# A change to a kernel

A Trainium2 kernel in raw Bass. Each change is traced through the code before it is run; then its result is given, and at the end why.

## The inputs

From the reference program:

~~~python
kernel_name = 'mk_gps_d1_gnn_r8_e2eb9b'
~~~

The reference program's inputs, by name, type and shape:

~~~text
x: float32 [6250, 256]
src: int32 [106250]
dst: int32 [106250]
edge_attr_64: float32 [106250, 64]
L0_gnn_u: float32 [64, 128]
L0_gnn_W1: float32 [448, 512]
L0_gnn_b1: float32 [512]
L0_gnn_W2: float32 [512, 256]
L0_gnn_b2: float32 [256]
L0_mix_Wq: float32 [4, 256, 256]
L0_mix_Wk: float32 [4, 256, 256]
L0_mix_Wv: float32 [4, 256, 256]
L0_mix_Wo: float32 [4, 256, 256]
L0_mix_bo: float32 [4, 256]
L0_mix_ln1_g: float32 [4, 256]
L0_mix_ln1_b: float32 [4, 256]
L0_mix_W1: float32 [4, 256, 1024]
L0_mix_b1: float32 [4, 1024]
L0_mix_W2: float32 [4, 1024, 256]
L0_mix_b2: float32 [4, 256]
L0_mix_ln2_g: float32 [4, 256]
L0_mix_ln2_b: float32 [4, 256]
L0_ffn_router_w: float32 [32, 256]
L0_ffn_router_b: float32 [32]
L0_ffn_W1: float32 [32, 256, 64]
L0_ffn_b1: float32 [32, 64]
L0_ffn_W2: float32 [32, 64, 256]
L0_ffn_b2: float32 [32, 256]
~~~

## The kernel

This version passes the check below. Parts that the changes do not touch are left out, as marked.

~~~python
from contextlib import ExitStack
import concourse.bass as bass
from concourse import mybir
F32 = mybir.dt.float32
F32R = mybir.dt.float32r
I32 = mybir.dt.int32
U16 = mybir.dt.uint16
BF16 = mybir.dt.bfloat16
U32 = mybir.dt.uint32
ALU = mybir.AluOpType
ACT = mybir.ActivationFunctionType
AX = mybir.AxisListType.X
P = 125
TILES = 50
D = 256
KC = D // 128
# ... lines 17 to 19 left out
GT = PAIR * P
# ... lines 21 to 33 left out
ESEGS = ETILES + TILES - 1
CH = 17
CHUNKS = ECOL // CH
GH = 512
GHC = GH // 128
GLOB = 128
EXP = 32
EXP_PART = 4
IDLE_SCATTER = 48
IDLE_SEGMENT = 1
EH = 64
YROW = D + 4
# ... lines 46 to 52 stand in the diff
RSQRT_MAGIC = float(0x5f3759df)
RND = 8388608.0
ROWS_LN = LAYERS * KC
NROW = 4 * ROWS_LN + LAYERS * FC + GHC + 1
NCONST = 10 + 128 // DH
SCALE = DH ** -0.25
SORT_AT = (2, 15)
SPARE = ETILES * SEG - EDGES
SPARE_P = SPARE // 2
XPIECE = 25
BLOCK_FIRST = (0, 4, 8, 12, 16, 20, 23)
BLOCK_LAST = (3, 7, 11, 15, 19, 22, 24)
# ... lines 65 to 84 left out
def build(nc, x, src, edge_attr, u, gW1, gb1, gW2, gb2, Wq, Wk, Wv, Wo, bo, ln1_g, ln1_b, mW1, mb1, mW2, mb2,
# ... lines 86 to 88 left out
    queries = [nc.dram_tensor(f"queries{i}", (N, D), F32, kind="Internal").ap() for i in range(2)]
    x_rows = x.rearrange("(p t) d -> p t d", t=TILES)
    query_rows = [q.rearrange("(p t) d -> p t d", t=TILES) for q in queries]
    edge_rows = edge_attr.rearrange("(p c) a -> p c a", c=ECOL)
    ctx = ExitStack()
    with ctx:
        def sb(name, shape, dt=F32, where=None):
            return (where or ctx).enter_context(nc.sbuf_tensor(name, shape, dt))
        def both(name, shape, where=None):
            return [sb(f"{name}_{n}", shape, F32R, where) for n in ("hi", "lo")]
        bank = [ctx.enter_context(nc.psum_tensor(f"bank{i}", [128, 512], F32)) for i in range(8)]
        PT, PQ, PQT, PM, PH0, PH1, PY, PS = bank
        PK, PMQ, PG, PGL = PQ, PM, PS, PY
        PH = [PH0, PH1]
        SEG_BANK = [PK, PG]
        ZS_BANK, O_BANK = [PT, PQ, PQT], [PH0, PH1, PY]
        res = sb("res", [P, TILES, YROW])
        ident = sb("ident", [128, 128])
        ones = sb("ones", [128, 128])
        tri = sb("tri", [128, 128])
        cols = sb("cols", [128, NROW])
        iota_node = sb("iota_node", [128, P])
        iota_seg = sb("iota_seg", [128, ESEGS])
        iota_part = sb("iota_part", [128, 1])
        ekind = sb("ekind", [128, ESEGS])
        ekind_i = sb("ekind_i", [1, ESEGS], I32)
        efirst_i = sb("efirst_i", [1, ESEGS], I32)
        segtmp = sb("segtmp", [1, ESEGS])
        xst = sb("xst", [P, TILES, 2])
        cnt = sb("cnt", [P, TILES])
        tot = sb("tot", [P, TILES])
# ... lines 120 to 145 left out
        h2 = sb("h2", [128, KC, GT], F32, layers)
# ... lines 147 to 177 left out
        w1 = both("w1", [128, KC, FF], layers)
        w2 = both("w2", [128, FC, D], layers)
        graph_raw = ExitStack()
        raw_g1 = sb("raw_g1", [128, 3, GH], F32, graph_raw)
        raw_gu = sb("raw_gu", [128, GH], F32, graph_raw)
# ... lines 183 to 197 left out
        h1 = both("h1", [128, KC, GT], layers)
        qT = sb("qT", [128, KC, GT], F32, layers)
        qin = sb("qin", [P, PAIR, D], F32, layers)
        hid = [sb(f"hid{i}", [128, 2, GT], F32, layers) for i in range(2)]
        hidh = [both(f"hidh{i}", [128, 2, GT], layers) for i in range(2)]
# ... lines 203 to 220 left out
        g1 = both("g1", [128, 3, GH], gnn)
        g2 = both("g2", [128, GHC, D], gnn)
        gnn.close()
        experts = ExitStack()
        fmask = sb("fmask", [P, TILES, EXP], F32, experts)
        fprod = sb("fprod", [P, TILES, EXP], F32, experts)
        fpos = sb("fpos", [P, TILES], F32, experts)
        fpos_i = sb("fpos_i", [P, TILES], I32, experts)
        fexp = sb("fexp", [P, TILES], F32, experts)
        fkind = sb("fkind", [128, FSEGS], F32, experts)
        fkind_i = sb("fkind_i", [1, FSEGS], I32, experts)
# ... lines 232 to 240 stand in the diff
        experts.close()
        weights_place = sb("weights_place", [128, 2 * (3 * GH + GHC * D) + 2 * PAIR * D + TILES * (2 * EA + 2) - PAIR * D])
# ... lines 243 to 249 stand in the diff
        g1col = sb("g1col", [128, GHC])
        tail_half = sb("tail_half", [P, PAIR])
        asum = sb("asum", [P, PAIR, EA])
        an = sb("an", [P, PAIR, 2 * EA])
        crec = sb("crec", [P, 2, PAIR, 1])
        gbn = sb("gbn", [P, PAIR, 6])
        gmv = sb("gmv", [P, PAIR, 2])
        gve = sb("gve", [P, PAIR])
        logit = sb("logit", [P, PAIR, EXP])
        best = sb("best", [P, PAIR, 8])
        besti = sb("besti", [P, PAIR, 8], U32)
        chosen = sb("chosen", [P, PAIR, EXP])
        before_j = sb("before_j", [P, 2, PAIR, EXP])
        rank_j = sb("rank_j", [P, PAIR, EXP])
# ... lines 264 to 270 stand in the diff
        xn = staged[:, 0:PAIR * D].rearrange("p (j d) -> p j d", j=PAIR)
        rw_in = staged[0:EXP, PAIR * D:PAIR * D + D]
        fb1_r = staged[0:EXP, PAIR * D + D:PAIR * D + D + EH]
        def sems(names):
            return [ctx.enter_context(nc.semaphore(n)) for n in names.split()]
        src_loaded, rows_loaded, w_mix, w_1, w_2, w_b2 = sems("src_loaded rows_loaded w_mix w_1 w_2 w_b2")
        X_LOADED = [ctx.enter_context(nc.semaphore(f"x_loaded{i}")) for i in range(TILES // XPIECE)]
        gw_raw, gw_hi, gw_lo, rw_raw, f_w, attr0, attr1 = sems("gw_raw gw_hi gw_lo rw_raw f_w attr0 attr1")
        consts, cols_T, cols_ready = sems("consts cols_T cols_ready")
        v_step, p_step = sems("v_step p_step")
        r_cnt, sort_pe = sems("r_cnt sort_pe")
# ... lines 282 to 299 left out
        gcol_pe, gcol_ready, n_in0, n_in1, n_xn, n_an, n_T = sems("gcol_pe gcol_ready n_in0 n_in1 n_xn n_an n_T")
        n_hi, n_lo, n_H, n_relu, n_hhi, n_hlo, n_Y, n_x, n_y = sems("n_hi n_lo n_H n_relu n_hhi n_hlo n_Y n_x n_y")
        n_ve, n_root, n_sh = sems("n_ve n_root n_sh")
        n_z, n_zT, n_zTs, n_log, n_top, rw_T, rw_ready = sems("n_z n_zT n_zTs n_log n_top rw_T rw_ready")
        F_IN = [ctx.enter_context(nc.semaphore(f"f_in{i}")) for i in range(YIN)]
        f_bias, f_ones, f_scat, f_z = sems("f_bias f_ones f_scat f_z")
        f_T, f_zT, f_w1, f_h, f_hTs, f_o = sems("f_T f_zT f_w1 f_h f_hTs f_o")
# ... lines 307 to 309 left out
        def mm(o, left, right, start, stop):
            return nc.tensor.matmul(o, left, right, start=start, stop=stop, skip_group_check=True)
        def mm3(o, left, right, start, stop):
            (lh, ll), (rh, rl) = left, right
            mm(o, lh, rh, start, False)
            mm(o, lh, rl, False, False)
            return mm(o, ll, rh, False, stop)
# ... lines 317 to 322 left out
        def at(halves, *where):
            return [h[where] for h in halves]
# ... lines 325 to 327 left out
        def segments(eng, depth, body):
            def step(q, r, live):
                body(live, lambda d: (YIN * q + (r - d), (r - d) % YIN, q if r >= d else q - 1,
                                      (r - d) % OUTS, YIN // OUTS * q + (r - d) // OUTS))
            for r in range(YIN):
                step(0, r, lambda d, r=r: d <= r)
            with eng.Fori(1, FSEGS // YIN) as q:
                for r in range(YIN):
                    step(q, r, lambda d: True)
            for r in range(depth):
                step(FSEGS // YIN, r, lambda d, r=r: d > r)
# ... lines 339 to 378 left out
        def chunks(b, k=KC, n=GT):
            return b[:, 0:k * n].rearrange("p (k n) -> p k n", k=k)
        def pair(t, g, n=D):
            return t[:, bass.ds(g * PAIR, PAIR), 0:n]
# ... lines 383 to 386 left out
        def f32(ap):
            return ap.bitcast(F32)
        def seg_turns(t):
            return range(SEG_STEP * t, SEG_STEP * (t + 1)) if 0 <= t < GROUPS else ()
        def load_segment(eng, n):
            first = eng.value_load(efirst_i[0:1, n:n + 1], min_val=0, max_val=(ETILES - 1) * SEG)
# ... lines 393 to 395 left out
            eng.dma_start(rows_in[n % RIN][:, :, :],
                          edges_sorted[bass.ds(first, SEG), :].rearrange("(p r) c -> p r c", r=SEGR)).then_inc(S_IN[n % RIN], 16)
# ... lines 398 to 409 left out
        def _(sp):
            sp.dma_start(src_i[:, :], src.rearrange("(p c) -> p c", c=ECOL)).then_inc(src_loaded, 16)
            for i in range(TILES // XPIECE):
                w = slice(i * XPIECE, (i + 1) * XPIECE)
# ... lines 414 to 521 left out
            def load_experts(part):
                if part == 0:
                    sp.dma_start(fw2[EH:EH + 1, :], fb2.rearrange("(a e) h -> a (e h)", a=1)).then_inc(f_w, 16)
                e = slice(part * EXP_PART, (part + 1) * EXP_PART)
                for k in range(KC):
                    sp.dma_start(fw1[:, k, part * EXP_PART * EH:(part + 1) * EXP_PART * EH].rearrange("p (e h) -> p e h", h=EH),
                                 fW1[e, k * 128:(k + 1) * 128, :].rearrange("e p h -> p e h")).then_inc(f_w, 16)
                sp.dma_start(fw2[0:EH, part * EXP_PART * D:(part + 1) * EXP_PART * D].rearrange("p (e h) -> p e h", h=D),
# ... lines 530 to 538 left out
            for n in range(FSEGS):
                first = sp.value_load(ffirst_i[0:1, n:n + 1], min_val=0, max_val=N - P)
                if n >= YIN:
                    sp.wait_ge(f_row, n - YIN + 1)
                    sp.wait_ge(f_idx, 2 * (n - YIN + 1))
                sp.dma_start(yin[n % YIN][:, :], tokens_sorted[bass.ds(first, P), :]).then_inc(F_IN[n % YIN], 16)
        @block_.gpsimd
        def _(pool):
            nc.gpsimd.memset(ones[:, :], 1.0).then_inc(consts, 1)
# ... lines 548 to 554 left out
            nc.gpsimd.affine_select(out=ident[:, :], in_=ones[:, :], compare_op=ALU.is_equal, fill=0.0,
                                    base=0, pattern=[[-1, 128]], channel_multiplier=1).then_inc(consts, 1)
            nc.gpsimd.affine_select(out=tri[:, :], in_=ones[:, :], compare_op=ALU.is_gt, fill=0.0,
# ... lines 558 to 583 left out
            def scatter(span):
                for i in range(*span):
# ... lines 586 to 593 left out
                    nc.gpsimd.indirect_dma_start(
                        out=edges_sorted, out_offset=bass.IndirectOffsetOnAxis(ap=pos_i[:, i:i + 1], axis=0),
                        in_=stage[:, slot, j, :], in_offset=None).then_inc(SCATTERED[slot], 16)
            def seg_low(n):
# ... lines 598 to 604 left out
                nc.gpsimd.tensor_tensor(kb[:, n % 4, :], rows_in[n % RIN][:, :, EA], ekind[:, n:n + 1].to_broadcast((128, SEGR)),
                                        ALU.subtract).then_inc(s_kb, 1)
# ... lines 607 to 609 left out
                nc.gpsimd.tensor_tensor(ehl[n % 4][:, :, EA + 2:2 * EA + 2], rows_in[n % RIN][:, :, 0:EA],
                                        f32(ehl[n % 4][:, :, 0:EA]), ALU.subtract).then_inc(s_lo, 1)
# ... lines 612 to 650 left out
            for t in range(TILES):
                nc.gpsimd.indirect_dma_start(
                    out=tokens_sorted, out_offset=bass.IndirectOffsetOnAxis(ap=fpos_i[:, t:t + 1], axis=0),
# ... lines 654 to 657 left out
            for n in range(FSEGS):
                pool.wait_ge(f_row, n + 1)
                pool.wait_ge(f_idx, 2 * n + 2)
                nc.gpsimd.indirect_dma_start(
                    out=out, out_offset=bass.IndirectOffsetOnAxis(ap=oidx[n % OUTS][:, :], axis=0),
                    in_=orow[n % OUTS][:, :], in_offset=None, bounds_check=N - 1, oob_is_err=False).then_inc(F_OUT[n % OUTS], 16)
            for slot in range(OUTS):
                pool.wait_ge(F_OUT[slot], 16 * (FSEGS // OUTS))
        @block_.scalar
        def _(act):
# ... lines 668 to 671 left out
            nc.scalar.copy(cols[:, :], PS[:, 0:NROW]).then_inc(cols_ready, 1)
# ... lines 673 to 679 left out
            def gelu(l, g, c):
# ... lines 681 to 686 left out
                for j in range(2):
                    a = nc.scalar.activation(hid[c % 2][:, j, :], chunks(PH[c % 2])[:, j, :], ACT.Gelu,
# ... lines 689 to 693 left out
                nc.scalar.copy(hidh[c % 2][0][:, :, :], hid[c % 2][:, :, :]).then_inc(f_hi, 1)
            def copy_queries(l, g):
# ... lines 696 to 699 left out
                nc.scalar.copy(qT[:, :, :], chunks(PQT)).then_inc(q_copied, 1)
            def attention_high(l, g):
# ... lines 702 to 705 left out
                nc.scalar.copy(h1[0][:, :, :], chunks(PT)).then_inc(a_hi, 1)
            def key_affine(l, g):
# ... lines 708 to 712 left out
                for k in range(KC):
                    a = ident_act(h2[:, k, :], chunks(PT)[:, k, :], scale=gcol(LN1_G, l, k), bias=gcol(LN1_B, l, k))
                a.then_inc(k_h, 1)
            def copy_keys(l, g):
# ... lines 717 to 720 left out
                nc.scalar.copy(kr[m % KR][:, :, :], paired(PK)).then_inc(k_copied, 1)
# ... lines 722 to 728 left out
            def copy_max(l, b):
                act.wait_ge(m_bc, block(l, b) + 1)
                act.wait_ge(g_sub, nth(l, BLOCK_FIRST[b]))
                nc.scalar.copy(mbc[:, :], PK[0:P, D:2 * D]).then_inc(m_copied, 1)
# ... lines 733 to 743 left out
            def down_high(l):
# ... lines 745 to 747 left out
                nc.scalar.copy(w2[0][:, :, :], raw[:, :].rearrange("p (k n) -> p k n", k=FC)).then_inc(w2_hi, 1)
            def warm_gelu():
                nc.scalar.activation(gelu_warm[:, 1:2], gelu_warm[:, 0:1], ACT.Gelu)
            def seg_hi(n):
# ... lines 752 to 757 left out
                nc.scalar.copy(ehl[n % 4][:, :, 0:EA], rows_in[n % RIN][:, :, 0:EA]).then_inc(s_hi, 1)
# ... lines 759 to 832 left out
            nc.scalar.copy(g1[0][:, 0:2, :], raw_g1[:, 0:2, :]).then_inc(gw_hi, 1)
            nc.scalar.copy(g1[0][:, 2, :], raw_g1[:, 2, :]).then_inc(gw_hi, 1)
# ... lines 835 to 841 left out
            def graph_high(g):
                act.wait_ge(n_T, g + 1)
                act.wait_ge(n_H, 2 * g)
                nc.scalar.copy(cT[0][:, 0:2, :], chunks(PT)).then_inc(n_hi, 1)
                nc.scalar.copy(cT[0][:, 2, :], PS[:, 0:GT]).then_inc(n_hi, 1)
            def graph_relu(g, c):
                act.wait_ge(n_H, 2 * g + c + 1)
                if g:
                    act.wait_ge(n_hlo, 2 * (g - 1) + c + 1)
                for j in range(2):
                    a = nc.scalar.activation(ghid[c][:, j, :], chunks(PH[c])[:, j, :], ACT.Relu,
                                             bias=g1col[:, 2 * c + j:2 * c + j + 1])
# ... lines 854 to 862 stand in the diff
                for j in range(PAIR):
                    row = res[:, PAIR * g + j, :]
                    a = ident_act(zt[:, j, :], row[:, 0:D], scale=row[:, D:D + 1], bias=row[:, D + 1:D + 2])
                a.then_inc(n_z, 1)
            def route_copy(g):
                act.wait_ge(n_zT, g + 1)
                act.wait_ge(n_log, g)
                nc.scalar.copy(zT[:, :, :], chunks(PQ)).then_inc(n_zTs, 1)
            graph_input(0)
            nc.scalar.copy(g2[0][:, :, :], raw_g2[:, :, :]).then_inc(gw_hi, 1)
            act.wait_ge(rw_T, 1)
            nc.scalar.copy(rwT[:, :, :], chunks(PQ, KC, EXP)).then_inc(rw_ready, 1)
            nc.scalar.copy(fb1T[:, :], PQ[0:EH, KC * EXP:(KC + 1) * EXP]).then_inc(rw_ready, 1)
            for i in range(1, GROUPS + 6):
# ... lines 877 to 879 left out
                    graph_relu(i - 2, 0)
                if live(5):
                    route_copy(i - 5)
                if live(2):
                    graph_hidden_high(i - 2, 0)
                    graph_relu(i - 2, 1)
                if live(1):
                    graph_high(i - 1)
                if live(2):
                    graph_hidden_high(i - 2, 1)
                if live(0):
# ... lines 891 to 917 stand in the diff
            def moments(st, t):
                nc.vector.bn_stats(st[:, t, :], res_row(t)).then_inc(v_step, 1)
                steps[0] += 1
            steps = [0]
            def step_(instruction):
                instruction.then_inc(v_step, 1)
                steps[0] += 1
            def stepped():
                dve.wait_ge(v_step, steps[0])
            def variance(st, w):
                two_mean, half_diff, m2, diff2, var_sum, var = (w[:, r, :] for r in range(6))
                stepped()
                step_(nc.vector.tensor_tensor(two_mean, st[:, :, 1], st[:, :, 4], ALU.add))
                step_(nc.vector.tensor_tensor(half_diff, st[:, :, 1], st[:, :, 4], ALU.subtract))
# ... lines 932 to 957 left out
            def segment_tables(nk, width, segs, kind, kind_int, first_int, turn, o):
# ... lines 959 to 972 left out
                nc.vector.tensor_tensor(segtmp[:, 0:segs], iota_seg[0:1, 0:segs], kind[0:1, 0:segs], ALU.subtract).then_inc(sort_dve, 1)
# ... lines 974 to 976 left out
            def kind_mask(i):
                if i >= KINDS + MASKS:
                    dve.wait_ge(e_acc, 2 * (i - KINDS - MASKS + 1))
                elif i >= MASKS:
                    dve.wait_ge(e_rank, i - MASKS + 1)
                nc.vector.tensor_scalar(kmask[i % MASKS][:, :], kind16[:, :], float(i % KINDS), None, ALU.is_equal).then_inc(e_mask, 1)
            def kind_place(b):
                for h in range(2):
                    part = slice(h * HALF, (h + 1) * HALF)
# ... lines 986 to 988 left out
            def first_ranks():
                one = ones[0:BOTH, 0:1].to_broadcast((BOTH, HALF))
                dve.wait_ge(sort_pe, 1)
                nc.vector.tensor_tensor_scan(first_rank[:, 0:HALF], one, PH0[0:BOTH, 0:HALF], 0.0, ALU.mult, ALU.add).then_inc(sort_dve, 1)
                dve.wait_ge(e_rank, KINDS)
                dve.wait_ge(sort_dve, 1)
                nc.vector.tensor_tensor_scan(first_rank[:, HALF:ECOL], one, PH1[0:BOTH, 0:HALF], first_rank[:, HALF - 1:HALF],
# ... lines 996 to 999 left out
                for h in range(2):
                    part = slice(h * HALF, (h + 1) * HALF)
                    nc.vector.tensor_tensor(first_rank[:, part], first_rank[:, part], PH[h][0:BOTH, 0:HALF], ALU.subtract).then_inc(sort_dve, 1)
                dve.wait_ge(sort_dve, 5)
                dve.wait_ge(sort_pe, 2)
                step_(nc.vector.tensor_copy(kcol[0:UPPER, 4:5], PY[0:UPPER, 130:131]))
                step_(nc.vector.tensor_scalar(kcol[UPPER:BOTH, 4:5], PY[UPPER:BOTH, 130:131], -float(EDGES), None, ALU.add))
# ... lines 1007 to 1014 left out
                nc.vector.tensor_tensor(column[UPPER:BOTH, :], first_rank[UPPER:BOTH, :], scr[1][UPPER:BOTH, :], ALU.subtract).then_inc(sort_dve, 1)
            dve.wait_ge(consts, NCONST)
            nc.vector.tensor_copy(tri16[:, :], tri[:, :]).then_inc(e_mask, 1)
            nc.vector.tensor_tensor(row16[:, :], ident[0:BOTH, 0:KINDS], ident[0:BOTH, UPPER:BOTH], ALU.add).then_inc(e_mask, 1)
# ... lines 1019 to 1068 left out
            def normalise(o, g, mv, r):
                for j in range(PAIR):
                    a = nc.vector.tensor_scalar(o[:, j, :], res_row(PAIR * g + j), mv[:, j, 0:1], r[:, j:j + 1], ALU.subtract, ALU.mult)
# ... lines 1072 to 1085 left out
            def attention_low(l, g):
                dve.wait_ge(a_hi, nth(l, g) + 1)
                nc.vector.tensor_tensor(h1[1][:, :, :], chunks(PT), f32(h1[0][:, :, :]), ALU.subtract).then_inc(a_lo, 1)
# ... lines 1089 to 1097 left out
            def hidden_low(l, g, c):
                dve.wait_ge(f_hi, 4 * nth(l, g) + c + 1)
                nc.vector.tensor_tensor(hidh[c % 2][1][:, :, :], hid[c % 2][:, :, :], f32(hidh[c % 2][0][:, :, :]),
                                        ALU.subtract).then_inc(f_lo, 1)
            def forward_residual(l, g):
# ... lines 1103 to 1105 left out
                nc.vector.tensor_tensor(pair(res, g), pair(res, g), paired(PY), ALU.add).then_inc(f_res, 1)
# ... lines 1107 to 1132 left out
            def block_max(l, b):
# ... lines 1134 to 1140 left out
                if b == 0:
                    step_(nc.vector.tensor_reduce(now, chunks(PK, KC, P), AX, ALU.max))
                    stepped()
                else:
                    before = mrun[:, 1 - b % 2, :]
                    step_(nc.vector.tensor_reduce(mnew[:, :], chunks(PK, KC, P), AX, ALU.max))
# ... lines 1147 to 1151 left out
                for k in range(KC):
                    a = nc.vector.tensor_scalar(dg[:, k, :], ident[:, :], now[:, k:k + 1], None, ALU.mult)
                a.then_inc(m_diag, 1)
                if b > 0:
                    if n > 1:
                        dve.wait_ge(m_scale, (BLOCKS - 1) * l + b - 1)
                    nc.vector.tensor_tensor(fd[:, :], before, now, ALU.subtract).then_inc(m_fall, 1)
            def subtract_max(l, g):
# ... lines 1160 to 1164 left out
                nc.vector.tensor_tensor(ek[m % 2][:, :, :], kr[m % KR][:, :, :], mbc[:, :].unsqueeze(1).to_broadcast((P, PAIR, D)),
                                        ALU.subtract).then_inc(g_sub, 1)
# ... lines 1167 to 1169 left out
            def add_block(l, b):
# ... lines 1171 to 1173 left out
                if b == 0:
                    nc.vector.tensor_copy(esacc[:, :], PQT[:, 500:504:2])
                    nc.vector.tensor_copy(acc[:, :, :], chunks(PG, KC, D)).then_inc(g_acc, 1)
# ... lines 1177 to 1180 left out
                for k in range(KC):
                    f = fexp_k[:, b % 2, k:k + 1]
                    nc.vector.scalar_tensor_tensor(out=esacc[:, k:k + 1], in0=esacc[:, k:k + 1], scalar=f,
                                                   in1=PQT[:, 500 + 2 * k:501 + 2 * k], op0=ALU.mult, op1=ALU.add)
                for k in range(KC):
                    f = fexp_k[:, b % 2, k:k + 1]
                    a = nc.vector.scalar_tensor_tensor(out=acc[:, k, :], in0=acc[:, k, :], scalar=f, in1=chunks(o, KC, D)[:, k, :],
# ... lines 1188 to 1190 left out
            def softmax_queries(l, g):
# ... lines 1192 to 1198 left out
                nc.vector.tensor_tensor(qd[:, :, :].rearrange(heads, d=DH), q3,
                                        qstat[:, 0, :].unsqueeze(2).to_broadcast((P, PAIR * HEADS, DH)),
                                        ALU.subtract).then_inc(s_sub, 1)
# ... lines 1202 to 1213 left out
            def up_low(l, k):
                if k == 0:
                    dve.wait_ge(w1_hi, l + 1)
                a = nc.vector.scalar_tensor_tensor(out=w1[1][:, k, :], in0=raw[:, k * FF:(k + 1) * FF], scalar=gcol(LN2_G, l, k),
                                                   in1=f32(w1[0][:, k, :]), op0=ALU.mult, op1=ALU.subtract)
                if k == KC - 1:
                    a.then_inc(w1_lo, 1)
            def up_bias(l):
# ... lines 1222 to 1225 left out
                nc.vector.tensor_tensor(b1p[:, :], PH0[:, 0:2 * FC:2], cols[:, r:r + FC], ALU.add).then_inc(b1_ready, 1)
            def down_low(l):
                dve.wait_ge(w2_hi, l + 1)
                nc.vector.tensor_tensor(w2[1][:, :, :], raw[:, :].rearrange("p (k n) -> p k n", k=FC), f32(w2[0][:, :, :]),
                                        ALU.subtract).then_inc(w2_lo, 1)
            def context(l):
# ... lines 1232 to 1238 left out
                for k in range(KC):
                    a = nc.vector.tensor_scalar(gn[:, k, :], chunks(PT, KC, D)[:, k, :], gcol(LN1_G, l, k), gcol(LN1_B, l, k),
# ... lines 1241 to 1245 left out
                nc.vector.tensor_tensor(ct[:, :, :], chunks(PH1, KC, 128), blockmask[:, :].unsqueeze(1).to_broadcast((128, KC, 128)),
# ... lines 1247 to 1250 left out
                nc.vector.scalar_tensor_tensor(out=mmat[:, :, :], in0=bo_b[:, :].unsqueeze(1).to_broadcast((128, KC, D)),
                                               scalar=1.0 / HEADS, in1=chunks(PY, KC, D), op0=ALU.mult, op1=ALU.add).then_inc(c_ready, 1)
            def seg_tiles(n, count):
                _, tiles = nc.values_load_multi_w_load_instructions(
                    ekind_i[0:1, n:n + count], engines=[mybir.EngineType.DVE], min_val=0, max_val=TILES - 1)
                return tiles
            def seg_add(n, tile):
                o = agg[:, bass.ds(tile, 1), :].rearrange("p a c -> p (a c)")
# ... lines 1259 to 1287 left out
            def key_step(t):
# ... lines 1289 to 1304 left out
                if t == TABLES_AT:
                    segment_tables(KINDS, SEG, ESEGS, ekind, ekind_i, efirst_i, 0, PY)
# ... lines 1307 to 1401 left out
            nc.vector.tensor_tensor(g1[1][:, 0:2, :], raw_g1[:, 0:2, :], f32(g1[0][:, 0:2, :]), ALU.subtract).then_inc(gw_lo, 1)
            nc.vector.tensor_tensor(g1[1][:, 2, :], raw_g1[:, 2, :], f32(g1[0][:, 2, :]), ALU.subtract).then_inc(gw_lo, 1)
            dve.wait_ge(gcol_pe, 1)
            nc.vector.tensor_tensor(g1col[:, :], PM[:, 0:2 * GHC:2], cols[:, NROW - 1 - GHC:NROW - 1], ALU.add).then_inc(gcol_ready, 1)
# ... lines 1406 to 1412 left out
                stepped()
                step_(nc.vector.reciprocal(crec[:, 1, :, :], crec[:, 0, :, :]))
            def graph_means(g):
                stepped()
                dve.wait_ge(n_T, g)
                twice = (P, PAIR, 2, EA)
                nc.vector.tensor_tensor(an[:, :, :].rearrange("p j (r a) -> p j r a", r=2), asum[:, :, :].unsqueeze(2).to_broadcast(twice),
                                        crec[:, 1, :, :].unsqueeze(3).to_broadcast(twice), ALU.mult).then_inc(n_an, 1)
            def graph_low(g):
                dve.wait_ge(n_hi, 2 * g + 2)
                nc.vector.tensor_tensor(cT[1][:, 0:2, :], chunks(PT), f32(cT[0][:, 0:2, :]), ALU.subtract).then_inc(n_lo, 1)
# ... lines 1424 to 1430 stand in the diff
                nc.vector.tensor_tensor(pair(res, g), pair(res, g), paired(PY), ALU.add).then_inc(n_y, 1)
                dve.wait_ge(n_y, g + 1)
                if g:
                    dve.wait_ge(n_sh, g)
                stepped()
                for j in range(PAIR):
                    step_(nc.vector.bn_stats(gbn[:, j, :], res_row(PAIR * g + j)))
                stepped()
                for j in range(PAIR):
                    step_(nc.vector.bn_aggr(gmv[:, j, :], gbn[:, j, :]))
                stepped()
# ... lines 1442 to 1446 left out
            def route_logits(g):
# ... lines 1448 to 1450 left out
                nc.vector.tensor_tensor(logit[:, :, :], PM[0:P, 0:PAIR * EXP].rearrange("p (j e) -> p j e", j=PAIR),
# ... lines 1452 to 1482 left out
            nc.vector.tensor_tensor(g2[1][:, :, :], raw_g2[:, :, :], f32(g2[0][:, :, :]), ALU.subtract).then_inc(gw_lo, 1)
# ... lines 1484 to 1516 left out
            nc.vector.tensor_copy(tot[:, 0:EXP], PS[0:P, 64:64 + EXP]).then_inc(sort_dve, 1)
            dve.wait_ge(sort_dve, SORT_AT[1] + 1)
            nc.vector.tensor_tensor_scan(totinc[:, 0:EXP], ones[0:P, 0:EXP], tot[:, 0:EXP], 0.0, ALU.mult, ALU.add).then_inc(sort_dve, 1)
            dve.wait_ge(sort_dve, SORT_AT[1] + 2)
            nc.vector.tensor_tensor(base[:, 0:EXP], totinc[:, 0:EXP], tot[:, 0:EXP], ALU.subtract).then_inc(sort_dve, 1)
            dve.wait_ge(sort_dve, SORT_AT[1] + 3)
            nc.vector.tensor_tensor(base[:, 0:EXP], base[:, 0:EXP], PS[0:P, 0:EXP], ALU.add).then_inc(sort_dve, 1)
            nc.vector.tensor_copy(kcol[0:EXP, 0:1], PS[0:EXP, 128:129]).then_inc(sort_dve, 1)
            dve.wait_ge(sort_dve, SORT_AT[1] + 4)
            stepped()
            step_(nc.vector.tensor_tensor(fprod[:, :, :], fmask[:, :, :], by_tile(base[:, 0:EXP]), ALU.mult))
            stepped()
            step_(nc.vector.tensor_reduce(fpos[:, :], fprod[:, :, :], AX, ALU.add))
# ... lines 1530 to 1546 stand in the diff
                    nc.vector.tensor_scalar(omiss[:, :], y[:, D + 3:D + 4], fkind[0:P, n:n + 1], float(4 * N),
                                            ALU.not_equal, ALU.mult).then_inc(f_idx, 1)
                    dve.wait_ge(f_idx, 2 * n + 1)
                    dve.wait_ge(F_OUT[n % OUTS], 16 * (n // OUTS))
                    nc.vector.tensor_tensor(oidx[n % OUTS][:, :], omiss[:, :], y[:, D + 2:D + 3], ALU.add).then_inc(f_idx, 1)
                    dve.wait_ge(f_o, n + 1)
                    nc.vector.scalar_tensor_tensor(out=orow[n % OUTS][:, :], in0=O_BANK[n % 3][0:P, 0:D], scalar=0.0, in1=y[:, 0:D],
                                                   op0=ALU.max, op1=ALU.add).then_inc(f_row, 1)
        @block_.tensor
        def _(pe):
            def transposes(o, i, n, k=KC):
                for j in range(PAIR):
                    for c in range(k):
                        a = nc.tensor.transpose(o[0:128, c, j * n:(j + 1) * n], i[:, j, c * 128:(c + 1) * 128], ident[0:n, 0:n])
                return a
            pe.wait_ge(consts, NCONST)
            def count_edges(k):
                pe.wait_ge(e_mask, SELECTORS + k + 1)
                for h in range(2):
                    a = mm(PH[h][0:BOTH, 0:HALF], count16[0:P, KINDS - 1 - k:KINDS - 1 - k + BOTH],
# ... lines 1567 to 1570 left out
            def edge_starts():
                pe.wait_ge(sort_dve, 5)
                mm(PY[0:BOTH, 130:131], tri[0:BOTH, 0:BOTH], kcol[:, 0:1], True, True).then_inc(sort_pe, 1)
            def edge_table():
                pe.wait_ge(sort_dve, SORT_AT[0] + 10)
                mm(PY[:, 0:ESEGS], ones[0:KINDS, :], cmp[0:KINDS, 0:ESEGS], True, True).then_inc(sort_pe, 1)
            def rank_edges(b):
# ... lines 1578 to 1580 left out
                for h in range(2):
                    part = slice(h * HALF, (h + 1) * HALF)
                    if b:
                        pe.wait_ge(e_acc, 2 * (b - 1) + h + 1)
                    mm(PH[h][0:P, 0:HALF], tri16[0:P, 0:P], kmask[(KINDS + b) % MASKS][:, part], True, False)
                    mm(PH[h][0:P, 0:HALF], row16[:, b:b + 1].to_broadcast((BOTH, P)), column[:, part], False, True).then_inc(e_rank, 1)
            def transpose_queries(l, g):
# ... lines 1588 to 1592 left out
                transposes(chunks(PQT), qin, P).then_inc(q_T, 1)
            def attend(l, g):
# ... lines 1595 to 1600 left out
                for j in range(PAIR):
                    for k in range(KC):
                        a = mm(PMQ[0:P, j * D:(j + 1) * D], qT[:, k, j * P:(j + 1) * P], mmat[:, k, :], k == 0, k == KC - 1)
                a.then_inc(a_prod, 1)
            def attention_transpose(l, g):
# ... lines 1606 to 1610 left out
                transposes(chunks(PT), xh1, P).then_inc(a_xT, 1)
            def up(l, g, c):
# ... lines 1613 to 1620 left out
                for m in range(2):
                    for k in range(KC):
                        a = mm3(chunks(PH[c % 2])[:, m, :], at(w1, slice(None), k, slice((2 * c + m) * 128, (2 * c + m + 1) * 128)),
                                at(h1, slice(None), k, slice(None)), k == 0, k == KC - 1)
                a.then_inc(f_up, 1)
            def down(l, g, c):
# ... lines 1627 to 1633 left out
                for m in range(2):
                    for j in range(PAIR):
                        a = mm3(PY[0:P, j * D:(j + 1) * D], at(hidh[c % 2], slice(None), m, slice(j * P, (j + 1) * P)),
                                at(w2, slice(None), 2 * c + m, slice(None)),
                                c == 0 and m == 0 and j == 0, c == FC // 2 - 1 and m == 1)
                a.then_inc(f_dn, 1)
            def key_transpose(l, g):
# ... lines 1641 to 1646 left out
                transposes(chunks(PT), xh2[m % XR], P).then_inc(k_xT, 1)
            def keys(l, g):
# ... lines 1649 to 1656 left out
                for j in range(PAIR):
                    for k in range(KC):
                        a = mm(PK[0:P, j * D:(j + 1) * D], h2[:, k, j * P:(j + 1) * P], wqk[:, k, 0:D], k == 0, k == KC - 1)
                a.then_inc(k_prod, 1)
            def queries_of(l, g):
# ... lines 1662 to 1666 left out
                for j in range(PAIR):
                    for k in range(KC):
                        a = mm(PMQ[0:P, j * D:(j + 1) * D], h2[:, k, j * P:(j + 1) * P], wqk[:, k, D:2 * D], k == 0, k == KC - 1)
                a.then_inc(s_prod, 1)
            def max_transpose(l, b):
                pe.wait_ge(m_pair, block(l, b) + 1)
                for k in range(KC):
                    a = nc.tensor.transpose(PK[:, k * P:(k + 1) * P], km[:, k * 128:(k + 1) * 128], ident[0:P, 0:P])
                a.then_inc(m_T, 1)
            def max_broadcast(l, b):
                pe.wait_ge(m_diag, block(l, b) + 1)
                mm(PK[0:P, D:2 * D], ones[:, 0:P], dg[:, :, :].rearrange("p k n -> p (k n)"), True, True).then_inc(m_bc, 1)
            def weigh(l, g):
# ... lines 1680 to 1685 left out
                elif first_of_block(g) and block(l, b):
                    pe.wait_ge(g_acc, block(l, b))
                for j in range(PAIR):
                    for h in range(KC):
                        a = mm(o[:, h * D:(h + 1) * D], ek[m % 2][:, j, h * 128:(h + 1) * 128], xh2[m % XR][:, j, :],
                               first_of_block(g) and j == 0 and h == 0, False)
                a.then_inc(g_prod, 1)
            def sum_transpose(l, b, after):
# ... lines 1694 to 1698 left out
                for h in range(KC):
                    for j in range(PAIR):
                        a = mm(PQT[:, 500 + 2 * h:502 + 2 * h], es[:, j, h * 128:(h + 1) * 128], ones[0:P, 0:2], j == 0, j == PAIR - 1)
                a.then_inc(g_sumT, 1)
            def up_bias(l, part):
# ... lines 1704 to 1708 left out
                for c in part:
                    for k in range(KC):
                        a = mm(PH0[:, 2 * c:2 * c + 1], raw[:, k * FF + c * 128:k * FF + (c + 1) * 128], gcol(LN2_B, l, k), k == 0, k == KC - 1)
                a.then_inc(b1_pe, 1)
            def context(l):
                pe.wait_ge(c_scaled, l + 1)
                for h in range(KC):
                    for k in range(KC):
                        a = nc.tensor.transpose(PT[:, k * D + h * 128:k * D + (h + 1) * 128], acc[:, h, k * 128:(k + 1) * 128], ident[:, :])
# ... lines 1718 to 1721 left out
                for h in range(KC):
                    for k in range(KC):
                        a = mm(PH1[:, h * 128:(h + 1) * 128], raw_vo[:, 0, k, h * 128:(h + 1) * 128],
# ... lines 1725 to 1728 left out
                for h in range(KC):
                    a = mm(PY[:, h * D:(h + 1) * D], ct[:, h, :], raw_vo[:, 1, h, :], True, True)
                a.then_inc(c_out, 1)
            def segment(n):
# ... lines 1733 to 1738 left out
                for j in range(SEGR):
                    a = mm(SEG_BANK[n % 2][0:P, 0:2 * EA + 2], oh[n % 4][:, j, :], ehl[n % 4][:, j, :], j == 0, j == SEGR - 1)
# ... lines 1741 to 1847 left out
            nc.tensor.transpose(PS[:, 0:NROW], colrows[:, :], ident[0:NROW, 0:NROW]).then_inc(cols_T, 1)
# ... lines 1849 to 1851 left out
            def graph_transpose(g):
# ... lines 1853 to 1855 left out
                transposes(chunks(PT), xn, P)
                for j in range(PAIR):
                    a = nc.tensor.transpose(PS[:, j * P:(j + 1) * P], an[:, j, :], ident[0:P, 0:P])
                a.then_inc(n_T, 1)
            def graph_up(g, c):
                pe.wait_ge(n_lo, 2 * g + 2)
                if g == 0:
                    pe.wait_ge(gw_lo, 2)
# ... lines 1864 to 1866 left out
                for m in range(2):
                    hc = slice((2 * c + m) * 128, (2 * c + m + 1) * 128)
                    for k in range(KC):
                        mm3(chunks(PH[c])[:, m, :], at(g1, slice(None), k, hc), at(cT, slice(None), k, slice(None)), k == 0, False)
                    for half in range(2):
                        a = mm(chunks(PH[c])[:, m, :], g1[half][:, 2, hc], cT[0][:, 2, :], False, half == 1)
                a.then_inc(n_H, 1)
            def graph_down(g, c):
                if g == 0:
                    pe.wait_ge(gw_lo, 3)
                if c == 0:
                    pe.wait_ge(n_y, g)
# ... lines 1879 to 1885 stand in the diff
                pe.wait_ge(n_z, g + 1)
                pe.wait_ge(n_zTs, g)
                pe.wait_ge(rw_ready, 2)
                transposes(chunks(PQ), zt, P).then_inc(n_zT, 1)
            def route_logits(g):
                pe.wait_ge(n_zTs, g + 1)
                pe.wait_ge(n_top, g)
                for j in range(PAIR):
                    for k in range(KC):
                        a = mm(PM[0:P, j * EXP:(j + 1) * EXP], zT[:, k, j * P:(j + 1) * P], rwT[:, k, :], k == 0, k == KC - 1)
                a.then_inc(n_log, 1)
            pe.wait_ge(s_add, ESEGS)
            pe.wait_ge(gw_raw, 80)
            for c in range(GHC):
                a = mm(PM[:, 2 * c:2 * c + 1], raw_gu[:, c * 128:(c + 1) * 128], cols[:, NROW - 1:NROW], True, True)
            a.then_inc(gcol_pe, 1)
            graph_transpose(0)
            pe.wait_ge(rw_raw, 48)
            for k in range(KC):
                nc.tensor.transpose(PQ[:, k * EXP:(k + 1) * EXP], rw_in[:, k * 128:(k + 1) * 128], ident[0:EXP, 0:EXP])
            nc.tensor.transpose(PQ[0:EH, KC * EXP:(KC + 1) * EXP], fb1_r, ident[0:EXP, 0:EXP]).then_inc(rw_T, 1)
# ... lines 1907 to 1917 left out
                if live(1):
                    graph_transpose(i - 1)
                if live(3):
                    graph_down(i - 3, 0)
                    graph_down(i - 3, 1)
            pe.wait_ge(r_cnt, 1)
            mm(PS[0:P, 0:EXP], tri[0:P, 0:P], cnt[:, 0:EXP], True, True)
            mm(PS[0:P, 64:64 + EXP], ones[0:P, 0:P], cnt[:, 0:EXP], True, True)
            mm(PS[0:EXP, 128:130], cnt[:, 0:EXP], ones[0:P, 0:2], True, True).then_inc(sort_pe, 1)
            pe.wait_ge(sort_dve, SORT_AT[1] + 5)
            mm(PS[0:EXP, 130:131], tri[0:EXP, 0:EXP], kcol[0:EXP, 0:1], True, True).then_inc(sort_pe, 1)
# ... lines 1929 to 1935 stand in the diff
                mm(PS[:, 256:256 + 128], ident[:, :], ones[:, :], True, True)
            pe.wait_ge(f_ones, 3)
# ... lines 1938 to 1959 stand in the diff
                    pe.wait_ge(f_z, n + 1)
                    if n >= 3:
                        pe.wait_ge(f_zT, n - 2)
                    for k in range(KC):
                        a = nc.tensor.transpose(ZS_BANK[n % 3][:, k * P:(k + 1) * P], zs[n % 2][:, k * 128:(k + 1) * 128], ident[0:P, 0:P])
                    a.then_inc(f_T, 1)
                for _ in range(IDLE_SEGMENT):
                    idle_product()
    return nc
INPUTS = ["x", "src", "edge_attr_64", "L0_gnn_u", "L0_gnn_W1", "L0_gnn_b1", "L0_gnn_W2", "L0_gnn_b2", "L0_mix_Wq", "L0_mix_Wk",
          "L0_mix_Wv", "L0_mix_Wo", "L0_mix_bo", "L0_mix_ln1_g", "L0_mix_ln1_b", "L0_mix_W1", "L0_mix_b1", "L0_mix_W2",
          "L0_mix_b2", "L0_mix_ln2_g", "L0_mix_ln2_b", "L0_ffn_router_w", "L0_ffn_router_b", "L0_ffn_W1", "L0_ffn_b1",
          "L0_ffn_W2", "L0_ffn_b2"]
def kernel(**inputs):
    import numpy as np
    import concourse.bacc as bacc
    from concourse.bass_utils import run_bass_kernel_spmd
    nc = bacc.Bacc("TRN2", target_bir_lowering=False, num_devices=1)
    arrays, args = {}, []
# ... lines 1979 to 1986 left out
~~~

## The check

Each version is built for the chip and then run in the instruction-level simulator with its race detector on. The run must end, and the outputs must be finite and agree with the reference within bounds. A version can fail by a data race, a semaphore race, a deadlock, NaN or inf, wrong values, a read of memory that it has not written, or a refusal by the build. The simulator fills memory that was never written with NaN and refuses most reads of bytes that still belong to an earlier tile.

## Change 1, to the kernel above

~~~diff
--- before.py
+++ after.py
@@ -46,7 +46,7 @@
 FSEGS = TILES + EXP - 1
 RIN = 6
 SEG_STEP = 6
-YIN = 9
+YIN = 12
 OUTS = 3
 LOADED_GAP = 9472
 EPS = 1e-5
@@ -232,9 +232,9 @@
         ffirst_i = sb("ffirst_i", [1, FSEGS], I32, experts)
         yin = [sb(f"yin{i}", [P, YROW], F32, experts) for i in range(YIN)]
         zs = [sb(f"zs{i}", [P, D], F32, experts) for i in range(2)]
-        zsT = [sb(f"zsT{i}", [128, KC, P], F32, experts) for i in range(2)]
+        zsT = [sb(f"zsT{i}", [128, KC, P], F32, experts) for i in range(3)]
         w1s = [sb(f"w1s{i}", [128, KC, EH], F32, experts) for i in range(3)]
-        hsT = [sb(f"hsT{i}", [EH + 1, P], F32, experts) for i in range(2)]
+        hsT = [sb(f"hsT{i}", [EH + 1, P], F32, experts) for i in range(3)]
         orow = [sb(f"orow{i}", [P, D], F32, experts) for i in range(OUTS)]
         omiss = sb("omiss", [P, 1], F32, experts)
         oidx = [sb(f"oidx{i}", [P, 1], I32, experts) for i in range(OUTS)]
@@ -243,7 +243,8 @@
         fw1 = sb("fw1", [128, KC, EXP * EH])
         loaded_place = sb("loaded_place", [128, LOADED_GAP // 4])
         fw2 = sb("fw2", [EH + 1, EXP * D])
-        raw_place = sb("raw_place", [128, 4 * GH + 16])
+        odd_place = [both(f"ghh_odd{i}", [128, 2, GT]) for i in range(2)]
+        raw_end = sb("raw_end", [128, 64])
         rb_b = sb("rb_b", [P, EXP])
         rwT = sb("rwT", [128, KC, EXP])
         fb1T = sb("fb1T", [EH, EXP])
@@ -264,7 +265,7 @@
         frank = sb("frank", [P, TILES])
         cT = both("cT", [128, 3, GT])
         ghid = [sb(f"ghid{i}", [128, 2, GT]) for i in range(2)]
-        ghh = [both(f"ghh{i}", [128, 2, GT]) for i in range(2)]
+        ghh = [[both(f"ghh{i}", [128, 2, GT]) for i in range(2)], odd_place]
         zt = sb("zt", [P, PAIR, D])
         zT = sb("zT", [128, KC, GT])
         staged = stage.rearrange("p s c r -> p (s c r)")
@@ -854,9 +855,12 @@
                 a.then_inc(n_relu, 1)
             def graph_hidden_high(g, c):
                 act.wait_ge(n_relu, 2 * g + c + 1)
-                if g:
-                    act.wait_ge(n_Y, 2 * (g - 1) + c + 1)
-                nc.scalar.copy(ghh[c][0][:, :, :], ghid[c][:, :, :]).then_inc(n_hhi, 1)
+                if g >= 2:
+                    act.wait_ge(n_Y, 2 * (g - 2) + c + 1)
+                elif g == 1:
+                    act.wait_ge(gw_lo, 2)
+                    act.wait_ge(gcol_pe, 1)
+                nc.scalar.copy(ghh[g % 2][c][0][:, :, :], ghid[c][:, :, :]).then_inc(n_hhi, 1)
             def route_input(g):
                 act.wait_ge(n_sh, g + 1)
                 act.wait_ge(n_zT, g)
@@ -891,27 +895,29 @@
                     graph_input(i)
                 if live(4):
                     route_input(i - 4)
-            act.wait_ge(f_bias, 2)
+            act.wait_ge(f_bias, 3)
             act.wait_ge(r_table, 2)
             act.wait_ge(f_w, 16 * (3 * (EXP // EXP_PART) + 1))
             experts_of = {}
-            for i in range(FSEGS + 2):
+            for i in range(FSEGS + 3):
                 if i < FSEGS:
-                    e = experts_of[i] = act.value_load(fkind_i[0:1, i:i + 1], min_val=0, max_val=EXP - 1)
-                    if i >= 3:
-                        act.wait_ge(f_h, i - 2)
-                    nc.scalar.copy(w1s[i % 3][:, :, :], fw1[:, :, bass.ds(e * EH, EH)]).then_inc(f_w1, 1)
                     act.wait_ge(F_IN[i % YIN], 16 * (i // YIN + 1))
                     if i >= 2:
                         act.wait_ge(f_T, i - 1)
                     y = yin[i % YIN]
                     ident_act(zs[i % 2][:, :], y[:, 0:D], scale=y[:, D:D + 1], bias=y[:, D + 1:D + 2]).then_inc(f_z, 1)
-                if i >= 2:
-                    n = i - 2
+                if 0 <= i - 1 < FSEGS:
+                    n = i - 1
+                    e = experts_of[n] = act.value_load(fkind_i[0:1, n:n + 1], min_val=0, max_val=EXP - 1)
+                    if n >= 3:
+                        act.wait_ge(f_h, n - 2)
+                    nc.scalar.copy(w1s[n % 3][:, :, :], fw1[:, :, bass.ds(e * EH, EH)]).then_inc(f_w1, 1)
+                if i >= 3:
+                    n = i - 3
                     act.wait_ge(f_h, n + 1)
-                    if n >= 2:
-                        act.wait_ge(f_o, n - 1)
-                    nc.scalar.activation(hsT[n % 2][0:EH, :], PM[0:EH, (n % 3) * P:(n % 3 + 1) * P], ACT.Relu,
+                    if n >= 3:
+                        act.wait_ge(f_o, n - 2)
+                    nc.scalar.activation(hsT[n % 3][0:EH, :], PM[0:EH, (n % 3) * P:(n % 3 + 1) * P], ACT.Relu,
                                          bias=fb1T[:, bass.ds(experts_of[n], 1)]).then_inc(f_hTs, 1)
         @block_.vector
         def _(dve):
@@ -1424,7 +1430,7 @@
                 nc.vector.tensor_tensor(cT[0][EA:2 * EA, 2, :], PS[EA:2 * EA, 0:GT], f32(cT[0][EA:2 * EA, 2, :]), ALU.subtract).then_inc(n_lo, 1)
             def graph_hidden_low(g, c):
                 dve.wait_ge(n_hhi, 2 * g + c + 1)
-                nc.vector.tensor_tensor(ghh[c][1][:, :, :], ghid[c][:, :, :], f32(ghh[c][0][:, :, :]), ALU.subtract).then_inc(n_hlo, 1)
+                nc.vector.tensor_tensor(ghh[g % 2][c][1][:, :, :], ghid[c][:, :, :], f32(ghh[g % 2][c][0][:, :, :]), ALU.subtract).then_inc(n_hlo, 1)
             def graph_residual(g):
                 dve.wait_ge(n_x, g + 1)
                 dve.wait_ge(n_Y, 2 * g + 2)
@@ -1530,17 +1536,17 @@
             stepped()
             nc.vector.tensor_tensor(fpos_i[:, :], fpos[:, :], frank[:, :], ALU.add).then_inc(f_posi, 1)
             segment_tables(EXP, P, FSEGS, fkind, fkind_i, ffirst_i, 1, PS)
-            for i in range(2):
+            for i in range(3):
                 nc.vector.memset(hsT[i][EH:EH + 1, :], 1.0).then_inc(f_bias, 1)
-            for i in range(1, FSEGS + 3):
+            for i in range(1, FSEGS + 5):
                 if i - 1 < FSEGS:
                     n = i - 1
                     dve.wait_ge(f_T, n + 1)
-                    if n >= 2:
-                        dve.wait_ge(f_h, n - 1)
-                    nc.vector.tensor_copy(zsT[n % 2][:, :, :], chunks(ZS_BANK[n % 3], KC, P)).then_inc(f_zT, 1)
-                if i >= 3:
-                    n = i - 3
+                    if n >= 3:
+                        dve.wait_ge(f_h, n - 2)
+                    nc.vector.tensor_copy(zsT[n % 3][:, :, :], chunks(ZS_BANK[n % 3], KC, P)).then_inc(f_zT, 1)
+                if i >= 5:
+                    n = i - 5
                     y = yin[n % YIN]
                     dve.wait_ge(f_idx, 2 * n)
                     dve.wait_ge(F_IN[n % YIN], 16 * (n // YIN + 1))
@@ -1879,7 +1885,7 @@
                 pe.wait_ge(n_hlo, 2 * g + c + 1)
                 for m in range(2):
                     for j in range(PAIR):
-                        a = mm3(PY[0:P, j * D:(j + 1) * D], at(ghh[c], slice(None), m, slice(j * P, (j + 1) * P)),
+                        a = mm3(PY[0:P, j * D:(j + 1) * D], at(ghh[g % 2][c], slice(None), m, slice(j * P, (j + 1) * P)),
                                 at(g2, slice(None), 2 * c + m, slice(None)), c == 0 and m == 0 and j == 0, c == 1 and m == 1)
                 a.then_inc(n_Y, 1)
             def route_transpose(g):
@@ -1929,7 +1935,7 @@
             pe.wait_ge(sort_dve, SORT_AT[1] + 10)
             mm(PS[:, 0:FSEGS], ones[0:EXP, :], cmp[0:EXP, 0:FSEGS], True, True).then_inc(sort_pe, 1)
             pe.wait_ge(f_w, 16 * (3 * (EXP // EXP_PART) + 1))
-            pe.wait_ge(f_bias, 2)
+            pe.wait_ge(f_bias, 3)
             pe.wait_ge(rw_ready, 2)
             pe.wait_ge(r_table, 2)
             def idle_product():
@@ -1938,22 +1944,22 @@
             for _ in range(IDLE_SCATTER):
                 idle_product()
             experts_of = {}
-            for i in range(1, FSEGS + 3):
-                if i >= 3:
-                    n = i - 3
+            for i in range(1, FSEGS + 5):
+                if i >= 5:
+                    n = i - 5
                     pe.wait_ge(f_hTs, n + 1)
                     if n >= 3:
                         pe.wait_ge(f_row, n - 2)
-                    mm(O_BANK[n % 3][0:P, 0:D], hsT[n % 2][:, :], fw2[:, bass.ds(experts_of[n] * D, D)], True, True).then_inc(f_o, 1)
-                if 0 <= i - 2 < FSEGS:
-                    n = i - 2
+                    mm(O_BANK[n % 3][0:P, 0:D], hsT[n % 3][:, :], fw2[:, bass.ds(experts_of[n] * D, D)], True, True).then_inc(f_o, 1)
+                if 0 <= i - 3 < FSEGS:
+                    n = i - 3
                     experts_of[n] = pe.value_load(fkind_i[0:1, n:n + 1], min_val=0, max_val=EXP - 1)
                     pe.wait_ge(f_w1, n + 1)
                     pe.wait_ge(f_zT, n + 1)
                     if n >= 3:
                         pe.wait_ge(f_hTs, n - 2)
                     for k in range(KC):
-                        a = mm(PM[0:EH, (n % 3) * P:(n % 3 + 1) * P], w1s[n % 3][:, k, :], zsT[n % 2][:, k, :], k == 0, k == KC - 1)
+                        a = mm(PM[0:EH, (n % 3) * P:(n % 3 + 1) * P], w1s[n % 3][:, k, :], zsT[n % 3][:, k, :], k == 0, k == KC - 1)
                     a.then_inc(f_h, 1)
                 if i - 1 < FSEGS:
                     n = i - 1
~~~

### Trace

1. The hunks in order.
- H1: `YIN` 9 to 12; touches `yin`, `F_IN`, the SP load loop, `segments`.
- H2: `zsT` and `hsT` go from 2 to 3 buffers inside `experts`.
- H3: `raw_place` is replaced by `odd_place` (four F32R tiles) and `raw_end`.
- H4: `ghh` becomes two sets indexed by `g % 2`.
- H5: `graph_hidden_high` waits on `n_Y` of g-2; g == 1 waits on `gw_lo`, `gcol_pe`.
- H6: ScalarE expert loop: `f_bias` 3, `w1s` copy at lag 1, Relu at lag 3 into `hsT[n % 3]`, reading PM.
- H7: `graph_hidden_low` indexes `ghh[g % 2]`.
- H8: VectorE: three memsets, `zsT[n % 3]`, output stage at lag 5.
- H9: `graph_down` reads `ghh[g % 2]`.
- H10: TensorE waits `f_bias` 3.
- H11: TensorE loop: down product at lag 5, up product into PM at lag 3.

2. H1. FSEGS = 50 + 32 - 1 = 81. The loop uses `n % YIN` and `16 * (n // YIN + 1)`. For n = 80: slot 8, value 112; slot 8 receives n = 8, 20, ..., 80, seven loads, 112. SP reuses a slot after `f_row >= n - 11`, the last read of segment n-12. `segments` uses `FSEGS // YIN`, which no longer divides evenly, but the printed expert loops do not call it. Any other caller is in lines left out.

3. H2, H3, space. `paired(PY)` holds PAIR·256 columns in a 512-column bank and GROUPS runs to index 24, so PAIR = 2 and GT = 250. `raw_place` was (2048 + 16)·4 = 8256 bytes. `odd_place` is 4·2000 = 8000, plus 256 for `raw_end`: 8256 before any padding. `experts` grows by 3·1040 + 1000 + 500 = 4620 bytes and aliases `weights_place`. The sum that places its end against `fw1` is not formed here.

4. H4, H5, H7, H9. Does `odd_place` overwrite raw weights still in use? The first write is at g = 1, after `gw_lo >= 2` (both `raw_g1` subtractions) and `gcol_pe >= 1` (the `raw_gu` products). `raw_g1` and `raw_gu` total 4·GH floats, the size of the old placeholder. ScalarE's own `raw_g1` copies feed those subtractions through `gw_hi`; that wait is in lines left out. For g = 2, c = 0 the wait is `n_Y >= 1`, the read of `ghh[0][0]` at g = 0. For g = 24, c = 1 it is `n_Y >= 46`, the read at g = 22. The low write follows `n_hhi`, which inherits these waits, and `graph_down` waits on `n_hlo`. The ring is guarded.

5. H6, H8, H10, SBUF rings. `f_bias` gets three increments and both waits ask for 3. `zsT[n % 3]` is rewritten after `f_h >= n - 2`, the read by segment n-3. `hsT[n % 3]` is rewritten after `f_o >= n - 2`. `w1s[n % 3]` keeps `f_h >= n - 2`. `experts_of[n]` is loaded at i = n+1 and used at n+3 on ScalarE, and at n+3 and n+5 on TensorE. Ranges: ScalarE ends at i = 83, n = 80; VectorE and TensorE end at i = 85, n = 80.

6. Deadlock? TensorE trip i needs `f_hTs >= i-4` (ScalarE trip i-2), `f_row >= i-7` (VectorE trip i-3), `f_w1 >= i-2` (ScalarE trip i-2), `f_zT >= i-2` (VectorE trip i-2) and `f_z >= i` (ScalarE trip i-1). ScalarE trip i needs `f_T >= i-1` (TensorE trip i-1), `f_h >= i-3` (trip i-1), `f_h >= i-2` (trip i) and `f_o >= i-5` (trip i-1). TensorE trip i needs nothing from ScalarE trip i. VectorE trip i needs `f_T >= i` and `f_o >= i-4`, both TensorE trip i. `yin` load n needs `f_row` of n-12, made at VectorE trip n-7, well before ScalarE trip n. No cycle forms.

7. PM bank. All three column slices `(n % 3) * P` lie in one bank. The Trainium skill, "PSUM — Partial Sum Buffer", states that two engines on the same bank and quadrant at once collide even on disjoint columns. Both accesses cover partitions 0:64. The question is whether up(n+1) is ordered after Relu(n).

8. Passing code. TensorE trip i ran down(i-3) behind `pe.wait_ge(f_hTs, n + 1)`, which is `f_hTs >= i-2`, then up(i-2). Relus 0..i-3 were complete before up(i-2) issued. Relu(i-2) waited for `f_h >= i-1`, that product's completion. The next up product, up(i-1), came at trip i+1 behind `f_hTs >= i-1`, Relu(i-2) complete. PM accesses strictly alternated, and the down stage's wait was what ordered them.

9. New code. Trip i runs down(i-5) behind `f_hTs >= i-4`, so Relus 0..i-5 are complete. Then up(i-3) runs with its own wait `f_hTs >= i-5`, which is weaker. Relu(i-4) is covered by neither.
- Trip 3: up(0) writes PM columns 0:125, `f_h` = 1.
- Trip 4: up(1) writes columns 125:250 with no `f_hTs` wait at all. Relu(0), ScalarE trip 3, waits only on `f_h >= 1`.
- Trip 40: up(37) has `f_hTs >= 36`, Relus to 35; Relu(36) is free.
- Trip 83: up(80) has `f_hTs >= 79`; Relu(79) is free.

10. Is there an indirect order? up(1) waits on `f_w1 >= 2`, issued in ScalarE trip 2, and `f_zT >= 2`, VectorE trip 2. The earlier TensorE wait `f_z >= 3` at trip 3 is ScalarE trip 2. None of these is ordered after Relu(0) in trip 3. The wait `f_z >= 4` comes after up(1) and is incremented before Relu(0) on ScalarE. In the other direction, Relu(0) is preceded in trip 3 by `f_T >= 2`, TensorE trip 2, and `f_h >= 1`; neither covers up(1), which raises `f_h` to 2. So the ScalarE read of PM columns 0:125 and the TensorE write of columns 125:250 have no order between them. The byte ranges are disjoint, and `start=True` clears bits only, so the values read are not overwritten; the fault is the shared bank.

11. Other banks. `O_BANK[n % 3]` keeps `f_row >= n - 2` and `f_o >= n + 1`; `ZS_BANK[n % 3]` keeps `f_zT >= n - 2` and `f_T >= n + 1`; each slot is a whole bank. `idle_product` writes PS as before. These hold.

12. Weighing. The SBUF rings, semaphore counts and loop ranges close on printed lines. The missing order of steps 9 and 10 follows from printed lines and recurs for every pair of segments from n = 0, on any schedule. An overlap of the grown `experts` region with `fw1` was not summed, a space refusal depends on lines left out, and both rank lower. The forecast is a PSUM bank conflict on PM between up(1) on TensorE and Relu(0) on ScalarE, reported as a data race.

Verdict before the run: it fails with a data race (chance of passing: 17 in 100).

### Result

The version failed with a data race.

~~~text
PsumBankConflict: PSUM bank conflict (core 0): Activation READ(bank3) and the earlier PE WRITE(bank3) both use PSUM bank 3, partitions 0-31, and nothing orders them: the earlier instruction is PE instruction #16050 and engine Activation is only synchronized with PE instructions through #16045.
Prior Instruction I-50879 :  PE Matmult out=[dt.float32@bank3_set+125:[[512, 64], [1, 125]]] in=[dt.float32@zsT1_set+125:[[250, 128], [1, 125]], dt.float32@w1s1_set+64:[[128, 128], [1, 64]]] start_tensor_calc=False stop_tensor_calc=True tile_size=(128, 64) tile_position=(0, 0)  update:S[f_h]++1
Current Instruction I-15610 : ACT Activation out=[dt.float32@hsT0_set:[[125, 64], [1, 125]]] in=[dt.float32@bank3_set:[[512, 64], [1, 125]], dt.float32@fb1T_set:R[Activation_tmp_15608][[32, 64], [1, 1]], 1, 0] func=ActivationFunctionType.Relu  update:S[f_hTs]++1
~~~

## Trying a fix

Steps 9 and 10 found it: PE's `f_h` product into bank3+125 from `zsT1`/`w1s1` is up(1); ACT's Relu(0) reads bank3 into `hsT0`, synchronized only through PE #16045, not #16050. The up stage needs its own wait for Relu(n-1), keeping all lags.

~~~diff
--- before.py
+++ after.py
@@ -1957,6 +1957,6 @@
                     pe.wait_ge(f_w1, n + 1)
                     pe.wait_ge(f_zT, n + 1)
-                    if n >= 3:
-                        pe.wait_ge(f_hTs, n - 2)
+                    if n >= 1:
+                        pe.wait_ge(f_hTs, n)
                     for k in range(KC):
                         a = mm(PM[0:EH, (n % 3) * P:(n % 3 + 1) * P], w1s[n % 3][:, k, :], zsT[n % 3][:, k, :], k == 0, k == KC - 1)
~~~

Up(n) now follows Relu(n-1), and Relu(n) still follows up(n), so accesses to PM alternate. TensorE trip i needs Relu(i-4) from ScalarE trip i-1, whose own `f_h` and `f_o` waits need only TensorE trips up to i-1, so no cycle forms. No space or count changes. The remaining risk is a later fault hidden by this one, likely in the grown `experts` region or the longer rings, whose printed guards close. Chance of passing: 88 in 100.

The patched version passed the check.

The run passed, so the race detector found `PM` ordered and no second fault behind it; the patched version was not run on a chip. The patch cures the fault. It gives up the overlap of up(n) with Relu(n-1), which one bank cannot allow while both use the same quadrants, and keeps the new lags and rings. The forecast's worry about the grown `experts` region rested on a sum that the trace did not form. No run tested the other hunks alone.

## Why change 1 failed

The deciding rule is in the Trainium skill, "PSUM — Partial Sum Buffer": two engines on one bank and quadrant at once collide even on disjoint columns. Before the change, the down stage's `pe.wait_ge(f_hTs, n + 1)` ran just ahead of the up product and gave this order.

On a chip an overlap raises `PSUM_COLLISION` and colliding reads mostly return wrong data (not run).

The trace in hindsight. Step 4 is wrong to call 4·GH floats the size of the old placeholder, which was `4 * GH + 16`; the deciding steps do not rest on it. Steps 8 to 10 decided the case and hold on the deciding points: the old protection, its absence at trip 4, and the exact pair.

Steps 2, 3 and 4 rested on left-out lines: callers of `segments`, an inferred PAIR = 2, which raw tiles lie under `odd_place`, and the `gw_hi` wait. The build accepted the space. The patched version leaves those parts of the change as they were, and no overlap with `fw1` tripped the check.

To carry over. When the lags of a software pipeline change and several ring slots are column slices of one PSUM bank on the same quadrants, recompute which wait orders each TensorE write after the previous segment's ScalarE or VectorE read. A wait sized to the slot ring protects the bytes, not the bank.
